# A change to a kernel

A Trainium2 kernel in raw Bass. Each change is traced through the code before it is run; then its result is given, and at the end why.

## The inputs

From the reference program:

~~~python
kernel_name = 'mk_macaron_d1_jaxref_r4_7e7b45'
_drawn_inputs = setup_inputs
def setup_inputs(seed: int=0):
    np.random.seed(seed)
    _w = jnp.asarray
    def _L0_attn_setup():
        import jax, jax.numpy as jnp
        import numpy as np
        DT = 0.01
        DAMP_MIN = 0.0005
        BATCH, SEQ, D_IN, N_STATE = (16, 512, 256, 128)
        key = jax.random.key(seed)
        k1, k2, k3, k4, k5 = jax.random.split(key, 5)
        u = jax.random.normal(k1, (BATCH, SEQ, D_IN), jnp.float32)
        A_real = jnp.minimum(jax.random.normal(k2, (N_STATE,), jnp.float32) * 0.1 - DAMP_MIN, -DAMP_MIN)
        A_imag = jax.random.normal(k3, (N_STATE,), jnp.float32)
        B = jax.random.normal(k4, (N_STATE, D_IN), jnp.float32) * 0.02
        C = jax.random.normal(k5, (D_IN, N_STATE), jnp.float32) * 0.02
        return {'u': u, 'A_real': A_real, 'A_imag': A_imag, 'B': B, 'C': C}
    _L0_attn_in = _L0_attn_setup()
    def _L0_ffn_setup():
        import jax, jax.numpy as jnp
        import numpy as np
        B, S, D, E, F = (2, 512, 256, 8, 1024)
        key = jax.random.key(seed)
        ks = jax.random.split(key, 4)
        return {'hidden_states': jax.random.normal(ks[0], (B, S, D), dtype=jnp.float32), 'Wr': jax.random.normal(ks[1], (D, E), dtype=jnp.float32) * (1.0 / np.sqrt(D)), 'W1': jax.random.normal(ks[2], (E, D, F), dtype=jnp.float32) * (1.0 / np.sqrt(D)), 'b1': jnp.zeros((E, F), dtype=jnp.float32), 'W2': jax.random.normal(ks[3], (E, F, D), dtype=jnp.float32) * (1.0 / np.sqrt(F)), 'b2': jnp.zeros((E, D), dtype=jnp.float32)}
    _L0_ffn_in = _L0_ffn_setup()
    _d = {'L0_attn_u': _L0_attn_in['u'], 'L0_attn_A_real': _L0_attn_in['A_real'], 'L0_attn_A_imag': _L0_attn_in['A_imag'], 'L0_attn_B': _L0_attn_in['B'], 'L0_attn_C': _L0_attn_in['C'], 'L0_ffn_Wr': _L0_ffn_in['Wr'], 'L0_ffn_W1': _L0_ffn_in['W1'], 'L0_ffn_b1': _L0_ffn_in['b1'], 'L0_ffn_W2': _L0_ffn_in['W2'], 'L0_ffn_b2': _L0_ffn_in['b2']}
    _x0 = _d['L0_attn_u']
    _d['L0_attn_u'] = jax.random.normal(jax.random.fold_in(jax.random.key(seed), 1), (1, 4096, 256), dtype=_x0.dtype)
    del _x0
    return _d
def setup_inputs(seed=0):
    import zlib
    import numpy as np
    out = dict(_drawn_inputs(seed))
    spreads = {'L0_ffn_b1': (0.0, 0.279), 'L0_ffn_b2': (0.0, 0.1)}
    factors = {}
    for name, (base, spread) in spreads.items():
        noise = np.random.default_rng([zlib.crc32(name.encode()), seed]).standard_normal(out[name].shape)
        drawn = base * np.exp(spread * noise) if base else spread * noise
        out[name] = jnp.asarray(drawn.astype(out[name].dtype))
    for name, factor in factors.items():
        out[name] = (out[name] * factor).astype(out[name].dtype)
    return out
~~~

## The kernel

This version passes the check below. Parts that the changes do not touch are left out, as marked.

~~~python
import math
from contextlib import ExitStack
import concourse.bass as bass
from concourse import mybir
F32 = mybir.dt.float32
F16 = mybir.dt.float16
BF16 = mybir.dt.bfloat16
I32 = mybir.dt.int32
U32 = mybir.dt.uint32
U8 = mybir.dt.uint8
ALU = mybir.AluOpType
ACT = mybir.ActivationFunctionType
AX = mybir.AxisListType.X
ABSMAX = bass.bass_isa.ReduceOp.absmax
P = 128
T = 4096
D = 256
DC = D // P
E = 8
F = 1024
FC = F // P
N = 128
NJ = T // P
CH = 512
CT = CH // P
NC = T // CH
NT = NJ + E - 1
NTE = NT + NT % 2
STEP = P // E
PAIRS = 2
RW = D + 2
NB = E + 1
GR = 8
RING = 6
EPS = 1e-5
DT = 0.01
BIG = 8192.0
SX = 2.0 ** 10
TOP = 2.0 ** 14
HB = float(D)
EXPONENT = 0x7F800000
TINY = 1e-30
WE = DC * F
WB = 2 * WE * 2
LAG = 4
NW = 2 * E
FIRST_LOW = NW - 3
COLUMNS = (NJ + 2, NT - 1)
class Chain:
    def __init__(self, engine, sem):
        self.engine, self.sem, self.n = engine, sem, 0
    def link(self, instruction):
        instruction.then_inc(self.sem, 1)
        self.n += 1
        self.engine.wait_ge(self.sem, self.n)
def macaron(nc, A):
    u, out = A["L0_attn_u"][0], A["out"][0]
    x1_dram = nc.dram_tensor("x_after_ffn1", [T, RW], F32, kind="Internal").ap()
    rec_dram = {ph: nc.dram_tensor(f"records_{ph}", [T, 4], F32, kind="Internal").ap() for ph in (1, 2)}
    x2_dram = nc.dram_tensor("x_after_ssm", [T, D], F32, kind="Internal").ap()
    ctx = ExitStack()
    with ctx:
        def sb(name, shape, dt=F32):
            return ctx.enter_context(nc.sbuf_tensor(name, shape, dt))
        def sem(name):
            return ctx.enter_context(nc.semaphore(name))
        ARENA = 15872
# ... lines 68 to 72 left out
        ident = sb("ident", [P, P])
        earlier = sb("earlier", [P, P], BF16)
# ... lines 75 to 85 left out
        b1t = sb("b1t", [P, E * FC])
# ... lines 87 to 89 left out
        rho = sb("rho", [P, 1])
        state = sb("state", [P, 2])
        wsum = sb("wsum", [P, NW])
        bound = sb("bound", [P, NW + E])
        wmag = bound[:, 0:NW]
        wscale = sb("wscale", [P, NW])
        gtop = sb("gtop", [P, 1])
        gall = sb("gall", [P, NW + E])
        xscale = sb("xscale", [P, E])
        hpow = sb("hpow", [P, E])
        hscale = sb("hscale", [P, E])
        inv1 = sb("inv1", [P, E])
        inv2 = sb("inv2", [P, E])
# ... lines 103 to 106 left out
        m2 = sb("m2", [P, NJ])
        sorti = sb("sorti", [P, NT, 3], I32)
        eid = sb("eid", [P, NT], I32)
        def view(at, *shape, dt=F32):
            size = 1
            for s in shape:
                size *= s
            words = size // 2 if dt in (F16, BF16) else size
            assert at + words <= ARENA
            a = big[:, 2 * E * WB + 4 * at:2 * E * WB + 4 * (at + words)].bitcast(dt)
            names = "abcd"[:len(shape)]
            if len(shape) == 1:
                return a
            return a.rearrange("p (" + " ".join(names) + ") -> p " + " ".join(names),
                               **{n: s for n, s in zip(names, shape)})
        xall = view(0, NC, CT, D)
        xt = [view(8192 + k * DC * CH, DC, CH) for k in range(2)]
# ... lines 124 to 127 left out
        gbc = view(12608, P)
        onesf = view(13120, P)
# ... lines 130 to 142 left out
        og = [view(6144 + k * RW, RW) for k in range(2)]
        xg = [view(8192 + k * D, D) for k in range(RING)]
        xng = [view(9728 + k * D, D) for k in range(2)]
        xts = [view(10240 + k * 256, 2, DC, P, dt=F16) for k in range(2)]
        outcols = [view(6912 + k * D, DC, P) for k in range(2)]
        xs = view(0, NJ, RW)
        uns = [view(NJ * RW + k * CT * D, CT, D) for k in range(2)]
# ... lines 150 to 158 left out
        recf = sb("recf", [P, RING, 4])
# ... lines 160 to 166 left out
        banks = ctx.enter_context(nc.psum_tensor("banks", [P, 8 * 512], F32))
        bank = [banks[:, 512 * k:512 * (k + 1)] for k in range(8)]
# ... lines 169 to 176 left out
        par_sb = sem("par_sb")
# ... lines 178 to 181 left out
        ext_t = sem("ext_t")
# ... lines 183 to 191 left out
        w_sum = sem("w_sum")
        w_sc = sem("w_sc")
        w_hi = sem("w_hi")
        w_lo = sem("w_lo")
        g_in = sem("g_in")
        owners = sem("owners")
        g_t = sem("g_t")
        g_max = sem("g_max")
        g_all = sem("g_all")
        inv_done = sem("inv_done")
        S = {}
        for ph in (1, 2):
            S[ph] = {k: sem(f"{k}_{ph}") for k in (
                "diff exps onehot counts slots vids rec_ready rec_stored vals row rowused sorted_sb sorted_all b2in xn turned "
                "xt_hi xt m1 gelu h_hi hsplit m2 o_chain o").split()}
            S[ph]["gath"] = [sem(f"gath{k}_{ph}") for k in range(RING)]
            S[ph]["scat"] = [sem(f"scat{k}_{ph}") for k in range(RING)]
        s_load = [sem(f"s_load{k}") for k in range(NC)]
# ... lines 210 to 221 left out
        def slot(q):
            return order[q]
        def width(q):
            return P if slot(q) < NJ else STEP * (NT - slot(q))
        def by_columns(q):
            return q >= 0 and COLUMNS[0] <= slot(q) < COLUMNS[1]
        def nth_by_columns(ph, q):
            return (ph - 1) * (COLUMNS[1] - COLUMNS[0]) + sum(by_columns(k) for k in range(q + 1))
        def in_slot(k):
            return len(range(k, NT, RING))
        def weight_parts(e, which):
            a = big[:, (2 * e + which) * WB:(2 * e + which + 1) * WB].bitcast(F16)
            if which == 0:
                a = a.rearrange("p (h w) -> p h w", h=2)
            else:
                a = a.rearrange("p (f h d) -> p h f d", f=FC, h=2)
            return a[:, 0], a[:, 1]
        def raw(e, which):
            a = big[:, (2 * e + which + LAG) * WB:(2 * e + which + LAG + 1) * WB].bitcast(F32)
            return a if which == 0 else a.rearrange("p (f d) -> p f d", f=FC)
        braw = view(14336, D)
        craw = view(14592, DC, N)
        b1raw = view(14848, P)[0:E * FC]
        araw = sb("araw", [P, 2])
        NPAR = 6
        BATCHES = ((0, 1), (1, 3), (3, 5), (5, NC))
        block = ctx.enter_context(nc.Block())
        @block.sync
        def _(sp):
            def load_x(c):
                sp.dma_start(xall[:, c], u_chunks[c]).then_inc(xload[c], 16)
# ... lines 253 to 258 left out
            def load_weights(n):
# ... lines 260 to 264 left out
                W = (W1, W2)[which]
# ... lines 266 to 284 left out
            def load_b2(ph):
                if ph == 1:
                    sp.wait_ge(S[ph]["sorted_sb"], 1)
                    sp.wait_ge(w_lo, FIRST_LOW + 2)
                else:
                    sp.wait_ge(s_stored[0], 16 * (NC // 2))
                    sp.wait_ge(s_sq, NC // 2)
                sp.dma_start(b2b, A["L0_ffn_b2"].rearrange("e d -> (e d)").partition_broadcast(P)) \
                    .then_inc(S[ph]["b2in"], 16)
            def store_records(ph):
                sp.wait_ge(S[ph]["rec_ready"], 1)
                sp.dma_start(rec_dram[ph].rearrange("(p j) k -> p j k", p=P), records[:]).then_inc(S[ph]["rec_stored"], 16)
            store_records(1)
            load_b2(1)
            for k in range(RING):
                sp.wait_ge(S[1]["scat"][k], 16 * in_slot(k))
            for c in range(NC):
                sp.dma_start(xs[:, c * CT:(c + 1) * CT, :], x1_chunks[c]).then_inc(s_load[c], 16)
            for c in range(NC):
                sp.wait_ge(s_x2, c + 1)
                sp.dma_start(x2_chunks[c], xs[:, c * CT:(c + 1) * CT, 0:D]).then_inc(s_stored[2 * c // NC], 16)
                if c == NC - 2:
                    load_b2(2)
            store_records(2)
            for k in range(RING):
                sp.wait_ge(S[2]["scat"][k], 16 * in_slot(k))
        @block.gpsimd
        def _(pool):
# ... lines 313 to 333 left out
            def ffn(ph, src, dst):
                s = S[ph]
                table = src
                pool.wait_ge(s["sorted_sb"], 1)
                if ph == 2:
                    for k in range(2):
                        pool.wait_ge(s_stored[k], 16 * (NC // 2))
                def fetch(q):
                    k = q % RING
                    if q >= RING:
                        pool.wait_ge(s["o"], q - RING + 1)
                    for to, source, index in ((xg[k], table, 0), (recf[:, k, :], rec_dram[ph], 1)):
                        if index == 1 and q == 0:
                            pool.wait_ge(s["sorted_all"], 1)
                            pool.wait_ge(s["rec_stored"], 16)
                        pool.indirect_dma_start(to, None, source, bass.IndirectOffsetOnAxis(
                            ap=sorti[:, slot(q), index:index + 1].bitcast(U32), axis=0)).then_inc(s["gath"][k], 16)
                def scatter(q):
                    pool.wait_ge(s["o"], q + 1)
                    pool.indirect_dma_start(dst, bass.IndirectOffsetOnAxis(ap=sorti[:, slot(q), 2:3].bitcast(U32), axis=0),
                                            og[q % 2] if ph == 1 else og[q % 2][:, 0:D], None, bounds_check=T - 1, oob_is_err=False) \
                        .then_inc(s["scat"][q % RING], 16)
                for q in range(RING):
                    fetch(q)
                for q in range(NT):
                    scatter(q)
                    if q + RING < NT:
                        fetch(q + RING)
# ... lines 362 to 373 left out
            def second_norm(of):
                chain.link(pool.tensor_scalar(m2[:, of], m2[:, of], 1.0 / D, EPS, ALU.mult, ALU.add))
                chain.link(pool.tensor_tensor(rstd[:, of], m2[:, of], mhalf[:, of], ALU.pow))
                pool.tensor_tensor(shift[:, of], nmean[:, of], rstd[:, of], ALU.mult).then_inc(s_nb2, 1)
# ... lines 378 to 402 left out
        def _(act):
# ... lines 404 to 410 left out
            def row_sums(e, which):
# ... lines 412 to 414 left out
                n = 2 * e + which
                if n:
                    act.wait_ge(w_sum, n)
                act.activation(to, src, ACT.Abs, accum_out=wsum[:, n:n + 1]).then_inc(w_sum, 1)
            def high_part(e, which):
                hi, lo = weight_parts(e, which)
                n = 2 * e + which
                act.wait_ge(w_sc, e + 1)
                if e >= 2:
                    act.wait_ge(w_lo, n - LAG + 1 if n + 1 < NW else FIRST_LOW + 1)
                act.activation(hi, raw(e, which), ACT.Copy, scale=wscale[:, n:n + 1]).then_inc(w_hi, 1)
            def odds(ph):
                act.wait_ge(S[ph]["diff"], 1)
                act.activation(rt[1], rt[0], ACT.Exp, bias=ln2[:, 0:1]).then_inc(S[ph]["exps"], 1)
# ... lines 429 to 468 left out
            def ffn(ph):
                s = S[ph]
                if ph == 2:
                    act.activation(spare[:], mhalf[:, 0:1], ACT.Gelu)
                def norm(q):
                    if q >= 2:
                        act.wait_ge(s["turned"], q - 1)
                    act.wait_ge(s["gath"][q % RING], q // RING * 32 + 32)
                    w = width(q)
                    act.activation(xng[q % 2][0:w], xg[q % RING][0:w], ACT.Identity, bias=recf[0:w, q % RING, 0:1],
                                   scale=recf[0:w, q % RING, 1:2]).then_inc(s["xn"], 1)
                experts = {}
                def high_x(q):
                    if q == 0:
                        act.wait_ge(owners, ph)
                        act.wait_ge(inv_done, 1)
                    e = experts[q] = act.value_load(eid[0:1, slot(q):slot(q) + 1], min_val=0, max_val=E - 1)
                    act.wait_ge(s["turned"], q + 1)
                    if q >= 2:
                        act.wait_ge(s["xt"], q - 1)
                        act.wait_ge(s["m1"], q * 2 - 2)
                    src = bank[6 + q % 2][:, 0:DC * P].rearrange("p (c t) -> p c t", c=DC)[:, :, 0:width(q)]
                    act.activation(xts[q % 2][:, 0, :, 0:width(q)], src, ACT.Copy, scale=xscale[:, bass.ds(e, 1)]).then_inc(s["xt_hi"], 1)
                def copy_columns(q):
                    w = width(q)
                    act.wait_ge(cols_done, nth_by_columns(ph, q))
                    src = bank[4 + q % 2][:, D:2 * D].rearrange("p (c t) -> p c t", c=DC)[:, :, 0:w]
                    act.copy(outcols[q % 2][:, :, 0:w], src).then_inc(cols_out, 1)
                norm(0)
                high_x(0)
                norm(1)
                if ph == 1:
                    act.activation(spare[:], mhalf[:, 0:1], ACT.Gelu)
                high_x(1)
                if ph == 1:
                    high_part(7, 1)
                norm(2)
                for q in range(NT):
                    e = experts[q]
                    for half in range(2):
                        act.wait_ge(s["m1"], q * 2 + half + 1)
                        if half == 0 and q >= 2:
                            act.wait_ge(s["hsplit"], q * 2 - 2)
                        for f in range(half * 4, half * 4 + 4):
                            src = bank[2 * (q % 2) + half][:, (f % 4) * P:(f % 4) * P + width(q)]
                            last = act.activation(hb[q % 2][:, f, 0:width(q)], src, ACT.Gelu,
                                                  bias=b1t[:, bass.ds(e * FC + f, 1)], scale=inv1[:, bass.ds(e, 1)])
                        last.then_inc(s["gelu"], 1)
                    if by_columns(q - 1):
                        copy_columns(q - 1)
                    if q + 2 < NT:
                        high_x(q + 2)
                    if q + 3 < NT:
                        norm(q + 3)
            ffn(1)
# ... lines 524 to 568 left out
        def _(dve):
# ... lines 570 to 598 left out
                last.then_inc(a_moments, 1)
            def weight_scales(e):
                two = slice(2 * e, 2 * e + 2)
                dve.wait_ge(w_sum, 2 * e + 2)
                link(dve.tensor_scalar(wsum[:, two], wsum[:, two], TINY, 1.0 / TOP, ALU.max, ALU.mult))
                link(dve.tensor_scalar(wmag[:, two].bitcast(I32), wsum[:, two].bitcast(I32), EXPONENT, None,
                                       ALU.bitwise_and))
                dve.reciprocal(wscale[:, two], wmag[:, two]).then_inc(w_sc, 1)
            def low_part(e, which):
                hi, lo = weight_parts(e, which)
                n = 2 * e + which
                dve.wait_ge(w_hi, n + 1)
                dve.scalar_tensor_tensor(lo, raw(e, which), wscale[:, n:n + 1], hi, ALU.mult, ALU.subtract) \
                    .then_inc(w_lo, 1)
            def parameters():
                dve.wait_ge(par_t, 1)
                for c in range(DC):
                    dve.scalar_tensor_tensor(wrc[:, c, 0:E], bank[5][:, E * FC:E * FC + E], -1.0 / D, wr[:, c, :], ALU.mult,
                                             ALU.add).then_inc(par_sb, 1)
                link(dve.tensor_copy(b1t[:], bank[5][:, 0:E * FC]))
                link(dve.tensor_reduce(bound[:, NW:NW + E], b1t[:].rearrange("p (e c) -> p e c", c=FC), AX, ALU.max,
                                       apply_absolute_value=True))
                dve.tensor_copy(bt[:], bank[4][:, 0:DC * N].rearrange("p (c n) -> p c n", c=DC))
                dve.tensor_copy(ct[:, 0:D], bank[4][:, DC * N:DC * N + D]).then_inc(par_sb, 1)
            def readout_of_x():
                dve.wait_ge(ext_t, 1)
                dve.tensor_copy(ct[:, D:D + NB], bank[7][:, 0:NB])
# ... lines 626 to 656 left out
                tmp = aa[:, part, :]
                link(dve.tensor_scalar(tmp, turn[:, col_b, :], col(15), None, ALU.mult))
                link(dve.scalar_tensor_tensor(back[:, part, :], turn[:, col_a, :], col(14), tmp, ALU.mult, how))
            def bounds_up():
                dve.wait_ge(g_t, 1)
                link(dve.tensor_reduce(gtop[0:NW + E, :], bank[7][0:NW + E, 0:P], AX, ALU.max))
                dve.tensor_scalar(gbc[0:NW + E, :], onesf[0:NW + E, :], gtop[0:NW + E, :], None, ALU.mult) \
                    .then_inc(g_max, 1)
            def product_scales():
                of = lambda t, k: t[:, 0:NW].rearrange("p (e k) -> p k e", k=2)[:, k, :]
                dve.wait_ge(g_all, 1)
                link(dve.tensor_copy(gall[:], bank[7][:, 256:256 + NW + E]))
                dve.tensor_scalar(inv1[:], of(gall, 0), 1.0 / SX, None, ALU.mult)
                link(dve.scalar_tensor_tensor(hpow[:], of(gall, 0), 2 * HB * TOP, gall[:, NW:NW + E], ALU.mult, ALU.add))
                link(dve.tensor_scalar(hpow[:].bitcast(I32), hpow[:].bitcast(I32), EXPONENT, None, ALU.bitwise_and))
                link(dve.scalar_tensor_tensor(inv2[:], of(gall, 1), 1.0 / TOP, hpow[:], ALU.mult, ALU.mult))
                link(dve.reciprocal(gall[:], gall[:]))
                link(dve.scalar_tensor_tensor(xscale[:], of(wmag, 0), SX, of(gall, 0), ALU.mult, ALU.mult))
                dve.scalar_tensor_tensor(hscale[:], of(wmag, 1), TOP, of(gall, 1), ALU.mult, ALU.mult)
                link(dve.reciprocal(hpow[:], hpow[:]))
                dve.tensor_tensor(hscale[:], hscale[:], hpow[:], ALU.mult).then_inc(inv_done, 1)
            je = lambda a: a.rearrange("p (j e) -> p j e", e=E)
            ej = lambda a: a.rearrange("p (e j) -> p e j", e=E)
            swap = lambda a: a.rearrange("p (e j) -> p j e", e=E)
# ... lines 681 to 765 left out
            def route_sorted(ph):
                s = S[ph]
                dve.wait_ge(s["rowused"], NJ // GR)
                number = bank[1][:, 0:NT]
                upper, empty, token, high = (view(12928 + NTE * k, NT) for k in range(4))
                dve.tensor_scalar(empty, number, 0.0, BIG, ALU.is_equal, ALU.mult)
                link(dve.tensor_scalar(upper, number, 0.0, None, ALU.is_gt))
                link(dve.tensor_tensor(token, number, upper, ALU.subtract))
                link(dve.scalar_tensor_tensor(token, token, float(T // 2), empty, ALU.add, ALU.add))
                dve.tensor_scalar(sorti[:, :, 0], token, float(T - 1), None, ALU.min).then_inc(s["sorted_sb"], 1)
                dve.wait_ge(s["sorted_sb"], 1)
                dve.tensor_scalar(sorti[:, :, 1], sorti[:, :, 0], P - 1, 5, ALU.bitwise_and, ALU.arith_shift_left)
                dve.tensor_copy(sorti[:, :, 2], token)
                link(dve.tensor_scalar(high.bitcast(I32), sorti[:, :, 0], 7, None, ALU.arith_shift_right))
                dve.tensor_tensor(sorti[:, :, 1], sorti[:, :, 1], high.bitcast(I32), ALU.add).then_inc(s["sorted_all"], 1)
            def ffn(ph):
# ... lines 782 to 784 left out
                def expert_of(q):
                    experts[q] = dve.value_load(eid[0:1, slot(q):slot(q) + 1], min_val=0, max_val=E - 1)
                def split_x(q):
                    w = width(q)
                    src = bank[6 + q % 2][:, 0:DC * P].rearrange("p (c t) -> p c t", c=DC)[:, :, 0:w]
                    sc = xscale[:, bass.ds(experts[q], 1)]
                    dve.wait_ge(s["xt_hi"], q + 1)
                    dve.scalar_tensor_tensor(xts[q % 2][:, 1, :, 0:w], src, sc, xts[q % 2][:, 0, :, 0:w], ALU.mult, ALU.subtract) \
                        .then_inc(s["xt"], 1)
                def split_h(q):
                    sc = hscale[:, bass.ds(experts[q], 1)]
                    if by_columns(q - 2):
                        dve.wait_ge(cols_done, nth_by_columns(ph, q - 2))
                    elif q >= 2:
                        dve.wait_ge(s["m2"], q - 1)
                    for half in range(2):
                        f = slice(4 * half, 4 * half + 4)
                        dve.wait_ge(s["gelu"], q * 2 + half + 1)
                        of = slice(0, width(q))
                        dve.tensor_scalar(hs[q % 2][:, 0, f, of], hb[q % 2][:, f, of], sc, None, ALU.mult) \
                            .then_inc(s["h_hi"], 1)
                        dve.wait_ge(s["h_hi"], q * 2 + half + 1)
                        dve.scalar_tensor_tensor(hs[q % 2][:, 1, f, of], hb[q % 2][:, f, of], sc,
                                                 hs[q % 2][:, 0, f, of], ALU.mult, ALU.subtract).then_inc(s["hsplit"], 1)
                def result(q):
                    e = experts[q]
                    if q == 0:
                        dve.wait_ge(s["b2in"], 16)
                    dve.wait_ge(s["m2"], q + 1)
                    if q >= 2:
                        dve.wait_ge(s["scat"][(q - 2) % RING], (q - 2) // RING * 16 + 16)
                    w = width(q)
                    o, acc = og[q % 2][0:w, 0:D], bank[4 + q % 2][0:w, 0:D]
                    i2 = inv2[0:w, bass.ds(e, 1)]
                    dve.scalar_tensor_tensor(o, acc, i2, b2b[0:w, bass.ds(e * D, D)], ALU.mult, ALU.add) \
                        .then_inc(s["o_chain"], 1)
                    dve.wait_ge(s["o_chain"], q + 1)
                    last = dve.scalar_tensor_tensor(o, o, recf[0:w, q % RING, 2:3], xg[q % RING][0:w], ALU.mult, ALU.add)
                    if ph == 1:
                        link(last)
                        link(dve.bn_stats(stats[0:w, q % 2, :], o))
                        last = dve.bn_aggr(og[q % 2][0:w, D:D + 2], stats[0:w, q % 2, :])
                    last.then_inc(s["o"], 1)
# ... lines 828 to 833 left out
                split_x(1)
                if ph == 1:
                    low_part(7, 1)
                split_h(0)
                for q in range(NT):
                    if q + 2 < NT:
                        split_x(q + 2)
                    if by_columns(q - 1):
                        result(q - 1)
                    if q + 1 < NT:
# ... lines 844 to 861 left out
            def scores_of_x():
                dve.wait_ge(a_lg, NC)
                link(dve.tensor_copy(logits[:], bank[6][:, 0:NJ * E].rearrange("p (j e) -> p j e", e=E)))
# ... lines 865 to 904 left out
            route_sorted(1)
            weight_scales(7)
            dve.wait_ge(w_sc, E)
            dve.sem_inc(g_in, 1)
            bounds_up()
            low_part(6, 0)
            product_scales()
            low_part(7, 0)
            ffn(1)
            both = lambda a: a.unsqueeze(1).to_broadcast([P, 2, CH])
# ... lines 915 to 976 left out
        def _(pe):
# ... lines 978 to 986 left out
            def turn_rows(src, to, done):
                for d in range(DC):
                    for i in range(CT):
                        last = pe.transpose(to[d][:, i * P:(i + 1) * P], src[:, i, d * P:(d + 1) * P], ident[:])
                last.then_inc(done, 1)
            def idle(times, to):
                for _ in range(times):
                    pe.matmul(to[:, 0:P], ident[:], iota_r[:], start=True, stop=True)
            def entry_turn(c):
                pe.wait_ge(xload[c], 16)
                if c >= 2:
                    pe.wait_ge(a_xt, c - 1)
                turn_rows(xall[:, c], bank[2 * (c % 2):2 * (c % 2) + 2], a_t)
            entry_turn(0)
            for c in range(NC):
                if c + 1 < NC:
                    entry_turn(c + 1)
                if c == 0:
                    pe.wait_ge(par_sb, DC)
                    for d in range(DC):
                        last = pe.matmul(bank[7][:, 0:NB], craw[:, d, :], wrc[:, d, :], start=(d == 0), stop=(d == DC - 1))
                    last.then_inc(ext_t, 1)
                pe.wait_ge(a_xt, c + 1)
                for i in range(CT):
                    at = (c * CT + i) * E
                    for d in range(DC):
                        last = pe.matmul(bank[6][:, at:at + E], xt[c % 2][:, d, i * P:(i + 1) * P], wrc[:, d, 0:E],
                                         start=(d == 0), stop=(d == DC - 1))
                last.then_inc(a_lg, 1)
            def largest_bounds():
                pe.wait_ge(g_in, 1)
                pe.transpose(bank[7][0:NW + E, 0:P], bound[:], ident[:]).then_inc(g_t, 1)
                pe.wait_ge(g_max, 1)
                pe.matmul(bank[7][:, 256:256 + NW + E], gbc[0:NW + E, :], ident[0:NW + E, 0:NW + E], start=True,
                          stop=True).then_inc(g_all, 1)
            def route(ph):
                s = S[ph]
                onehot = rt[3][:, 0:E * NJ // 2].bitcast(BF16)
                pe.wait_ge(s["onehot"], 1)
                if ph == 1:
                    pe.wait_ge(par_sb, 1 + DC)
                by_expert = onehot.rearrange("p (j e) -> p e j", e=E)
                counted = [bank[0][:, 256 * k:256 * k + 256].rearrange("p (e j) -> p e j", e=E) for k in range(2)]
                pe.matmul(counted[0], earlier[:], by_expert, start=True, stop=True)
                pe.matmul(counted[1], ones[:], by_expert, start=True, stop=True).then_inc(s["counts"], 1)
                if ph == 2:
                    idle(18, bank[2])
                pe.wait_ge(s["vals"], 1)
                for g in range(NJ // GR):
                    pe.wait_ge(s["row"], g + 1)
                    for j in range(GR * g, GR * g + GR):
                        last = pe.matmul(bank[1][:, 0:NTE], onerow[:, j, :], sval[:, j, :], start=(j == 0), stop=(j == NJ - 1))
                    last.then_inc(s["rowused"], 1)
                if ph == 2:
                    idle(12, bank[2])
            def ffn(ph):
                s = S[ph]
                def turn_tile(q):
                    pe.wait_ge(s["xn"], q + 1)
                    if q >= 2:
                        pe.wait_ge(s["xt"], q - 1)
                    w = width(q)
                    for d in range(DC):
                        last = pe.transpose(bank[6 + q % 2][:, d * P:d * P + w], xng[q % 2][0:w, d * P:(d + 1) * P],
                                            ident[0:w, 0:w])
                    last.then_inc(s["turned"], 1)
                def weights_of(q):
                    return pe.snap(pe.value_load(eid[0:1, slot(q):slot(q) + 1], min_val=0, max_val=E - 1) * (2 * WB))
                def product1(q, w, meanwhile=None):
                    pe.wait_ge(s["xt"], q + 1)
                    n_cols = width(q)
                    for half in range(2):
                        acc = bank[2 * (q % 2) + half]
                        if q >= 2:
                            pe.wait_ge(s["gelu"], q * 2 - 3 + half)
                        blocks = [[big[:, bass.ds(w + 2 * (wpart * WE + d * F + f * P), 2 * P)].bitcast(F16)
                                   for wpart in range(2) for d in range(DC)] for f in range(4 * half, 4 * half + 4)]
                        for block_of in blocks[0] + blocks[1] + blocks[2] + blocks[3]:
                            pe.lower_ap(block_of, for_matmul_weights=True)
                        for f, weights in enumerate(blocks):
                            n = 0
                            for wpart in range(2):
                                for d in range(DC):
                                    for xpart in range(2 - wpart):
                                        last = pe.matmul(acc[:, f * P:f * P + n_cols], weights[wpart * DC + d],
                                                         xts[q % 2][:, xpart, d, 0:n_cols], start=(n == 0), stop=(n == 5))
                                        n += 1
                        last.then_inc(s["m1"], 1)
                        if half == 0 and meanwhile is not None:
                            turn_tile(meanwhile)
                def product2(q, w):
                    of = slice(0, width(q))
                    acc = bank[4 + q % 2][of, 0:D]
                    if q >= 2:
                        pe.wait_ge(s["o_chain"], q - 1)
                    if q == 0 and ph == 1:
                        pe.wait_ge(w_lo, NW)
                    for half in range(2):
                        pe.wait_ge(s["hsplit"], q * 2 + half + 1)
                        fs = range(4 * half, 4 * half + 4)
                        parts = [[big[:, bass.ds(w + (WB + (2 * f + h) * 2 * D), 2 * D)].bitcast(F16) for h in range(2)] for f in fs]
                        for block_of in parts[0] + parts[1] + parts[2] + parts[3]:
                            pe.lower_ap(block_of)
                        for f, (high, low) in zip(fs, parts):
                            pe.matmul(acc, hs[q % 2][:, 0, f, of], high, start=(f == 0), stop=False)
                            pe.matmul(acc, hs[q % 2][:, 0, f, of], low, start=False, stop=False)
                            last = pe.matmul(acc, hs[q % 2][:, 1, f, of], high, start=False, stop=(f == FC - 1))
                    last.then_inc(s["m2"], 1)
# ... lines 1095 to 1124 left out
                for q in range(NT):
                    if q + 1 < NT:
                        w_next = weights_of(q + 1)
                    if q + 2 < NT:
                        turn_tile(q + 2)
                    if q + 1 < NT:
                        product1(q + 1, w_next)
                    if by_columns(q - 1):
# ... lines 1133 to 1136 left out
                        product2(q, w)
                    w = w_next
            route(1)
            largest_bounds()
            ffn(1)
            def turn_chunk(c):
                if c >= 1:
                    pe.wait_ge(s_uts, c)
                for i in range(CT):
                    pe.wait_ge(s_un, c * CT + i + 1)
                    for d in range(DC):
                        last = pe.transpose(bank[d][:, i * P:(i + 1) * P], uns[c % 2][:, i, d * P:(d + 1) * P], ident[:])
                    if c == 0 and i + 1 < CT:
                        idle(1, bank[2])
                last.then_inc(s_ut, 1)
                if c == 0:
                    idle(4, bank[2])
# ... lines 1154 to 1202 left out
INPUTS = ("L0_attn_u L0_attn_A_real L0_attn_A_imag L0_attn_B L0_attn_C L0_ffn_Wr L0_ffn_W1 L0_ffn_b1 L0_ffn_W2 "
          "L0_ffn_b2").split()
def kernel(**inputs):
# ... lines 1206 to 1210 left out
    aps = {name: nc.dram_tensor(name, a.shape, F32, kind="ExternalInput").ap() for name, a in arrays.items()}
    aps["out"] = nc.dram_tensor("out", (1, T, D), F32, kind="ExternalOutput").ap()
# ... lines 1213 to 1215 left out
~~~

## The check

Each version is built for the chip and then run in the instruction-level simulator with its race detector on. The run must end, and the outputs must be finite and agree with the reference within bounds. A version can fail by a data race, a semaphore race, a deadlock, NaN or inf, wrong values, a read of memory that it has not written, or a refusal by the build. The simulator fills memory that was never written with NaN and refuses most reads of bytes that still belong to an earlier tile. The race detector takes semaphore waits and drains, with what follows from them, as order. Queue order serves between TensorE's matmuls and transposes, except in the row-tile case below; on another engine it does not order a compute instruction's write after an earlier compute instruction's read, whatever the distance. It also counts as data races, when nothing orders them, two engines on one PSUM bank and 32-partition quadrant, reads included; two matmuls from different row tiles of one tiling mode into one bank and quadrant; and two Pool instructions in which different Q7 cores both read or both write the same 16 partitions, the cores being counted from each operand's start partition. A wait on an engine's compute instruction covers its earlier compute instructions. Most reads of SBUF or PSUM bytes last written under another tensor's name are refused, padding included.

## Change 1, to the kernel above

~~~diff
--- before.py
+++ after.py
@@ -35,11 +35,12 @@
 EPS = 1e-5
 DT = 0.01
 BIG = 8192.0
-SX = 2.0 ** 10
 TOP = 2.0 ** 14
-HB = float(D)
+ROOT = 2.0 ** 64
+SMALLEST = 2.0 ** -114
 EXPONENT = 0x7F800000
-TINY = 1e-30
+BY_PE = 2
+TURNS = 3
 WE = DC * F
 WB = 2 * WE * 2
 LAG = 4
@@ -90,12 +91,9 @@
         rho = sb("rho", [P, 1])
         state = sb("state", [P, 2])
         wsum = sb("wsum", [P, NW])
-        bound = sb("bound", [P, NW + E])
-        wmag = bound[:, 0:NW]
+        bound = sb("bound", [P, E])
+        wmag = sb("wmag", [P, NW])
         wscale = sb("wscale", [P, NW])
-        gtop = sb("gtop", [P, 1])
-        gall = sb("gall", [P, NW + E])
-        xscale = sb("xscale", [P, E])
         hpow = sb("hpow", [P, E])
         hscale = sb("hscale", [P, E])
         inv1 = sb("inv1", [P, E])
@@ -143,7 +141,8 @@
         og = [view(6144 + k * RW, RW) for k in range(2)]
         xg = [view(8192 + k * D, D) for k in range(RING)]
         xng = [view(9728 + k * D, D) for k in range(2)]
-        xts = [view(10240 + k * 256, 2, DC, P, dt=F16) for k in range(2)]
+        xts = [view(10240 + k * 256, 2, DC, P, dt=F16) for k in range(TURNS)]
+        xrows = [view(11008 + k * 256, 2, D, dt=F16) for k in range(2)]
         outcols = [view(6912 + k * D, DC, P) for k in range(2)]
         xs = view(0, NJ, RW)
         uns = [view(NJ * RW + k * CT * D, CT, D) for k in range(2)]
@@ -193,17 +192,15 @@
         w_sc = sem("w_sc")
         w_hi = sem("w_hi")
         w_lo = sem("w_lo")
-        g_in = sem("g_in")
+        w_all = sem("w_all")
         owners = sem("owners")
-        g_t = sem("g_t")
-        g_max = sem("g_max")
-        g_all = sem("g_all")
+        b1_sum = sem("b1_sum")
         inv_done = sem("inv_done")
         S = {}
         for ph in (1, 2):
             S[ph] = {k: sem(f"{k}_{ph}") for k in (
                 "diff exps onehot counts slots vids rec_ready rec_stored vals row rowused sorted_sb sorted_all b2in xn turned "
-                "xt_hi xt m1 gelu h_hi hsplit m2 o_chain o").split()}
+                "xt_hi xt xt_in m1 gelu h_hi hsplit m2 o_chain o").split()}
             S[ph]["gath"] = [sem(f"gath{k}_{ph}") for k in range(RING)]
             S[ph]["scat"] = [sem(f"scat{k}_{ph}") for k in range(RING)]
         s_load = [sem(f"s_load{k}") for k in range(NC)]
@@ -227,6 +224,8 @@
             return q >= 0 and COLUMNS[0] <= slot(q) < COLUMNS[1]
         def nth_by_columns(ph, q):
             return (ph - 1) * (COLUMNS[1] - COLUMNS[0]) + sum(by_columns(k) for k in range(q + 1))
+        def nth_turn(q):
+            return q - BY_PE + 1
         def in_slot(k):
             return len(range(k, NT, RING))
         def weight_parts(e, which):
@@ -239,6 +238,8 @@
         def raw(e, which):
             a = big[:, (2 * e + which + LAG) * WB:(2 * e + which + LAG + 1) * WB].bitcast(F32)
             return a if which == 0 else a.rearrange("p (f d) -> p f d", f=FC)
+        def sums(e):
+            return bank[4 + e % 2][:, 256:258]
         braw = view(14336, D)
         craw = view(14592, DC, N)
         b1raw = view(14848, P)[0:E * FC]
@@ -294,8 +295,21 @@
             def store_records(ph):
                 sp.wait_ge(S[ph]["rec_ready"], 1)
                 sp.dma_start(rec_dram[ph].rearrange("(p j) k -> p j k", p=P), records[:]).then_inc(S[ph]["rec_stored"], 16)
+            def turn_tiles(ph):
+                s = S[ph]
+                for q in range(BY_PE, NT):
+                    sp.wait_ge(s["xt"], q + 1)
+                    if q > BY_PE:
+                        sp.wait_ge(s["xt_in"], 16 * nth_turn(q - 1))
+                    if q >= TURNS:
+                        sp.wait_ge(s["m1"], 2 * (q - TURNS) + 2)
+                    w = width(q)
+                    sp.dma_start_transpose(xts[q % TURNS].rearrange("p h c t -> p (h c) t")[:, :, 0:w],
+                                           xrows[q % 2][0:w].rearrange("t h d -> t (h d)")) \
+                        .then_inc(s["xt_in"], 16)
             store_records(1)
             load_b2(1)
+            turn_tiles(1)
             for k in range(RING):
                 sp.wait_ge(S[1]["scat"][k], 16 * in_slot(k))
             for c in range(NC):
@@ -306,6 +320,7 @@
                 if c == NC - 2:
                     load_b2(2)
             store_records(2)
+            turn_tiles(2)
             for k in range(RING):
                 sp.wait_ge(S[2]["scat"][k], 16 * in_slot(k))
         @block.gpsimd
@@ -415,7 +430,7 @@
                 n = 2 * e + which
                 if n:
                     act.wait_ge(w_sum, n)
-                act.activation(to, src, ACT.Abs, accum_out=wsum[:, n:n + 1]).then_inc(w_sum, 1)
+                act.activation(to, src, ACT.Square, accum_out=wsum[:, n:n + 1]).then_inc(w_sum, 1)
             def high_part(e, which):
                 hi, lo = weight_parts(e, which)
                 n = 2 * e + which
@@ -472,23 +487,24 @@
                     act.activation(spare[:], mhalf[:, 0:1], ACT.Gelu)
                 def norm(q):
                     if q >= 2:
-                        act.wait_ge(s["turned"], q - 1)
+                        act.wait_ge(s["xt"], q - 1)
                     act.wait_ge(s["gath"][q % RING], q // RING * 32 + 32)
                     w = width(q)
-                    act.activation(xng[q % 2][0:w], xg[q % RING][0:w], ACT.Identity, bias=recf[0:w, q % RING, 0:1],
-                                   scale=recf[0:w, q % RING, 1:2]).then_inc(s["xn"], 1)
+                    shift_of, rstd_of = (recf[0:w, q % RING, k:k + 1] for k in range(2))
+                    act.activation(xng[q % 2][0:w], xg[q % RING][0:w], ACT.Identity, bias=shift_of, scale=rstd_of) \
+                        .then_inc(s["xn"], 1)
+                    if q >= BY_PE:
+                        if q - 2 >= BY_PE:
+                            act.wait_ge(s["xt_in"], 16 * nth_turn(q - 2))
+                        act.activation(xrows[q % 2][0:w, 0, :], xg[q % RING][0:w], ACT.Identity, bias=shift_of,
+                                       scale=rstd_of).then_inc(s["xt_hi"], 1)
                 experts = {}
+                def expert_of(q):
+                    experts[q] = act.value_load(eid[0:1, slot(q):slot(q) + 1], min_val=0, max_val=E - 1)
                 def high_x(q):
-                    if q == 0:
-                        act.wait_ge(owners, ph)
-                        act.wait_ge(inv_done, 1)
-                    e = experts[q] = act.value_load(eid[0:1, slot(q):slot(q) + 1], min_val=0, max_val=E - 1)
                     act.wait_ge(s["turned"], q + 1)
-                    if q >= 2:
-                        act.wait_ge(s["xt"], q - 1)
-                        act.wait_ge(s["m1"], q * 2 - 2)
                     src = bank[6 + q % 2][:, 0:DC * P].rearrange("p (c t) -> p c t", c=DC)[:, :, 0:width(q)]
-                    act.activation(xts[q % 2][:, 0, :, 0:width(q)], src, ACT.Copy, scale=xscale[:, bass.ds(e, 1)]).then_inc(s["xt_hi"], 1)
+                    act.copy(xts[q % TURNS][:, 0, :, 0:width(q)], src).then_inc(s["xt_hi"], 1)
                 def copy_columns(q):
                     w = width(q)
                     act.wait_ge(cols_done, nth_by_columns(ph, q))
@@ -503,6 +519,10 @@
                 if ph == 1:
                     high_part(7, 1)
                 norm(2)
+                act.wait_ge(owners, ph)
+                act.wait_ge(inv_done, 1)
+                for q in range(2):
+                    expert_of(q)
                 for q in range(NT):
                     e = experts[q]
                     for half in range(2):
@@ -517,7 +537,7 @@
                     if by_columns(q - 1):
                         copy_columns(q - 1)
                     if q + 2 < NT:
-                        high_x(q + 2)
+                        expert_of(q + 2)
                     if q + 3 < NT:
                         norm(q + 3)
             ffn(1)
@@ -599,10 +619,10 @@
                 last.then_inc(a_moments, 1)
             def weight_scales(e):
                 two = slice(2 * e, 2 * e + 2)
-                dve.wait_ge(w_sum, 2 * e + 2)
-                link(dve.tensor_scalar(wsum[:, two], wsum[:, two], TINY, 1.0 / TOP, ALU.max, ALU.mult))
-                link(dve.tensor_scalar(wmag[:, two].bitcast(I32), wsum[:, two].bitcast(I32), EXPONENT, None,
+                dve.wait_ge(w_all, e + 1)
+                link(dve.tensor_scalar(wmag[:, two].bitcast(I32), sums(e).bitcast(I32), 1, EXPONENT, ALU.arith_shift_right,
                                        ALU.bitwise_and))
+                link(dve.tensor_scalar(wmag[:, two], wmag[:, two], SMALLEST, ROOT / TOP, ALU.max, ALU.mult))
                 dve.reciprocal(wscale[:, two], wmag[:, two]).then_inc(w_sc, 1)
             def low_part(e, which):
                 hi, lo = weight_parts(e, which)
@@ -616,8 +636,8 @@
                     dve.scalar_tensor_tensor(wrc[:, c, 0:E], bank[5][:, E * FC:E * FC + E], -1.0 / D, wr[:, c, :], ALU.mult,
                                              ALU.add).then_inc(par_sb, 1)
                 link(dve.tensor_copy(b1t[:], bank[5][:, 0:E * FC]))
-                link(dve.tensor_reduce(bound[:, NW:NW + E], b1t[:].rearrange("p (e c) -> p e c", c=FC), AX, ALU.max,
-                                       apply_absolute_value=True))
+                dve.tensor_reduce(bound[:], b1t[:].rearrange("p (e c) -> p e c", c=FC), AX, ALU.max,
+                                  apply_absolute_value=True)
                 dve.tensor_copy(bt[:], bank[4][:, 0:DC * N].rearrange("p (c n) -> p c n", c=DC))
                 dve.tensor_copy(ct[:, 0:D], bank[4][:, DC * N:DC * N + D]).then_inc(par_sb, 1)
             def readout_of_x():
@@ -657,24 +677,15 @@
                 tmp = aa[:, part, :]
                 link(dve.tensor_scalar(tmp, turn[:, col_b, :], col(15), None, ALU.mult))
                 link(dve.scalar_tensor_tensor(back[:, part, :], turn[:, col_a, :], col(14), tmp, ALU.mult, how))
-            def bounds_up():
-                dve.wait_ge(g_t, 1)
-                link(dve.tensor_reduce(gtop[0:NW + E, :], bank[7][0:NW + E, 0:P], AX, ALU.max))
-                dve.tensor_scalar(gbc[0:NW + E, :], onesf[0:NW + E, :], gtop[0:NW + E, :], None, ALU.mult) \
-                    .then_inc(g_max, 1)
             def product_scales():
-                of = lambda t, k: t[:, 0:NW].rearrange("p (e k) -> p k e", k=2)[:, k, :]
-                dve.wait_ge(g_all, 1)
-                link(dve.tensor_copy(gall[:], bank[7][:, 256:256 + NW + E]))
-                dve.tensor_scalar(inv1[:], of(gall, 0), 1.0 / SX, None, ALU.mult)
-                link(dve.scalar_tensor_tensor(hpow[:], of(gall, 0), 2 * HB * TOP, gall[:, NW:NW + E], ALU.mult, ALU.add))
+                of = lambda k: wmag[:].rearrange("p (e k) -> p k e", k=2)[:, k, :]
+                dve.wait_ge(b1_sum, 1)
+                dve.tensor_copy(inv1[:], of(0))
+                link(dve.scalar_tensor_tensor(hpow[:], of(0), 2 * D ** 0.5 * TOP, bank[5][:, 128:128 + E], ALU.mult, ALU.add))
                 link(dve.tensor_scalar(hpow[:].bitcast(I32), hpow[:].bitcast(I32), EXPONENT, None, ALU.bitwise_and))
-                link(dve.scalar_tensor_tensor(inv2[:], of(gall, 1), 1.0 / TOP, hpow[:], ALU.mult, ALU.mult))
-                link(dve.reciprocal(gall[:], gall[:]))
-                link(dve.scalar_tensor_tensor(xscale[:], of(wmag, 0), SX, of(gall, 0), ALU.mult, ALU.mult))
-                dve.scalar_tensor_tensor(hscale[:], of(wmag, 1), TOP, of(gall, 1), ALU.mult, ALU.mult)
-                link(dve.reciprocal(hpow[:], hpow[:]))
-                dve.tensor_tensor(hscale[:], hscale[:], hpow[:], ALU.mult).then_inc(inv_done, 1)
+                link(dve.tensor_scalar(hpow[:], hpow[:], 1.0 / TOP, None, ALU.mult))
+                dve.tensor_tensor(inv2[:], of(1), hpow[:], ALU.mult)
+                dve.reciprocal(hscale[:], hpow[:]).then_inc(inv_done, 1)
             je = lambda a: a.rearrange("p (j e) -> p j e", e=E)
             ej = lambda a: a.rearrange("p (e j) -> p e j", e=E)
             swap = lambda a: a.rearrange("p (e j) -> p j e", e=E)
@@ -786,11 +797,14 @@
                     experts[q] = dve.value_load(eid[0:1, slot(q):slot(q) + 1], min_val=0, max_val=E - 1)
                 def split_x(q):
                     w = width(q)
-                    src = bank[6 + q % 2][:, 0:DC * P].rearrange("p (c t) -> p c t", c=DC)[:, :, 0:w]
-                    sc = xscale[:, bass.ds(experts[q], 1)]
                     dve.wait_ge(s["xt_hi"], q + 1)
-                    dve.scalar_tensor_tensor(xts[q % 2][:, 1, :, 0:w], src, sc, xts[q % 2][:, 0, :, 0:w], ALU.mult, ALU.subtract) \
-                        .then_inc(s["xt"], 1)
+                    if q < BY_PE:
+                        src = bank[6 + q % 2][:, 0:DC * P].rearrange("p (c t) -> p c t", c=DC)[:, :, 0:w]
+                        dve.tensor_tensor(xts[q % TURNS][:, 1, :, 0:w], src, xts[q % TURNS][:, 0, :, 0:w], ALU.subtract) \
+                            .then_inc(s["xt"], 1)
+                    else:
+                        dve.tensor_tensor(xrows[q % 2][0:w, 1, :], xng[q % 2][0:w], xrows[q % 2][0:w, 0, :], ALU.subtract) \
+                            .then_inc(s["xt"], 1)
                 def split_h(q):
                     sc = hscale[:, bass.ds(experts[q], 1)]
                     if by_columns(q - 2):
@@ -834,10 +848,11 @@
                 split_x(1)
                 if ph == 1:
                     low_part(7, 1)
+                split_x(2)
                 split_h(0)
                 for q in range(NT):
-                    if q + 2 < NT:
-                        split_x(q + 2)
+                    if q + 3 < NT:
+                        split_x(q + 3)
                     if by_columns(q - 1):
                         result(q - 1)
                     if q + 1 < NT:
@@ -905,10 +920,8 @@
             route_sorted(1)
             weight_scales(7)
             dve.wait_ge(w_sc, E)
-            dve.sem_inc(g_in, 1)
-            bounds_up()
+            product_scales()
             low_part(6, 0)
-            product_scales()
             low_part(7, 0)
             ffn(1)
             both = lambda a: a.unsqueeze(1).to_broadcast([P, 2, CH])
@@ -997,15 +1010,24 @@
                 if c >= 2:
                     pe.wait_ge(a_xt, c - 1)
                 turn_rows(xall[:, c], bank[2 * (c % 2):2 * (c % 2) + 2], a_t)
+            def sum_over_partitions(e):
+                pe.wait_ge(w_sum, 2 * e + 2)
+                if e >= 2:
+                    pe.wait_ge(w_sc, e - 1)
+                pe.matmul(sums(e), onesf, wsum[:, 2 * e:2 * e + 2], start=True, stop=True).then_inc(w_all, 1)
             entry_turn(0)
             for c in range(NC):
                 if c + 1 < NC:
                     entry_turn(c + 1)
+                if c == 4:
+                    sum_over_partitions(1)
                 if c == 0:
                     pe.wait_ge(par_sb, DC)
                     for d in range(DC):
                         last = pe.matmul(bank[7][:, 0:NB], craw[:, d, :], wrc[:, d, :], start=(d == 0), stop=(d == DC - 1))
                     last.then_inc(ext_t, 1)
+                    pe.wait_ge(par_sb, DC + 1)
+                    pe.matmul(bank[5][:, 128:128 + E], onesf, bound[:], start=True, stop=True).then_inc(b1_sum, 1)
                 pe.wait_ge(a_xt, c + 1)
                 for i in range(CT):
                     at = (c * CT + i) * E
@@ -1013,12 +1035,11 @@
                         last = pe.matmul(bank[6][:, at:at + E], xt[c % 2][:, d, i * P:(i + 1) * P], wrc[:, d, 0:E],
                                          start=(d == 0), stop=(d == DC - 1))
                 last.then_inc(a_lg, 1)
-            def largest_bounds():
-                pe.wait_ge(g_in, 1)
-                pe.transpose(bank[7][0:NW + E, 0:P], bound[:], ident[:]).then_inc(g_t, 1)
-                pe.wait_ge(g_max, 1)
-                pe.matmul(bank[7][:, 256:256 + NW + E], gbc[0:NW + E, :], ident[0:NW + E, 0:NW + E], start=True,
-                          stop=True).then_inc(g_all, 1)
+                if c == 1:
+                    sum_over_partitions(0)
+                if c == 5:
+                    sum_over_partitions(2)
+            sum_over_partitions(3)
             def route(ph):
                 s = S[ph]
                 onehot = rt[3][:, 0:E * NJ // 2].bitcast(BF16)
@@ -1031,6 +1052,9 @@
                 pe.matmul(counted[1], ones[:], by_expert, start=True, stop=True).then_inc(s["counts"], 1)
                 if ph == 2:
                     idle(18, bank[2])
+                else:
+                    for e in range(4, E - 1):
+                        sum_over_partitions(e)
                 pe.wait_ge(s["vals"], 1)
                 for g in range(NJ // GR):
                     pe.wait_ge(s["row"], g + 1)
@@ -1043,8 +1067,6 @@
                 s = S[ph]
                 def turn_tile(q):
                     pe.wait_ge(s["xn"], q + 1)
-                    if q >= 2:
-                        pe.wait_ge(s["xt"], q - 1)
                     w = width(q)
                     for d in range(DC):
                         last = pe.transpose(bank[6 + q % 2][:, d * P:d * P + w], xng[q % 2][0:w, d * P:(d + 1) * P],
@@ -1053,7 +1075,10 @@
                 def weights_of(q):
                     return pe.snap(pe.value_load(eid[0:1, slot(q):slot(q) + 1], min_val=0, max_val=E - 1) * (2 * WB))
                 def product1(q, w, meanwhile=None):
-                    pe.wait_ge(s["xt"], q + 1)
+                    if q < BY_PE:
+                        pe.wait_ge(s["xt"], q + 1)
+                    else:
+                        pe.wait_ge(s["xt_in"], 16 * nth_turn(q))
                     n_cols = width(q)
                     for half in range(2):
                         acc = bank[2 * (q % 2) + half]
@@ -1069,7 +1094,7 @@
                                 for d in range(DC):
                                     for xpart in range(2 - wpart):
                                         last = pe.matmul(acc[:, f * P:f * P + n_cols], weights[wpart * DC + d],
-                                                         xts[q % 2][:, xpart, d, 0:n_cols], start=(n == 0), stop=(n == 5))
+                                                         xts[q % TURNS][:, xpart, d, 0:n_cols], start=(n == 0), stop=(n == 5))
                                         n += 1
                         last.then_inc(s["m1"], 1)
                         if half == 0 and meanwhile is not None:
@@ -1125,8 +1150,6 @@
                 for q in range(NT):
                     if q + 1 < NT:
                         w_next = weights_of(q + 1)
-                    if q + 2 < NT:
-                        turn_tile(q + 2)
                     if q + 1 < NT:
                         product1(q + 1, w_next)
                     if by_columns(q - 1):
@@ -1137,7 +1160,7 @@
                         product2(q, w)
                     w = w_next
             route(1)
-            largest_bounds()
+            sum_over_partitions(E - 1)
             ffn(1)
             def turn_chunk(c):
                 if c >= 1:
~~~

### Trace

1. Hunks in order.
- Constants: SX, HB, TINY go; ROOT=2^64, SMALLEST=2^-114, BY_PE=2, TURNS=3 come.
- `bound` becomes [P,8], `wmag` its own tensor; gtop, gall, xscale go.
- `xts` gets 3 slots at words 10240..11008; new `xrows`, 2 slots, words 11008..11520.
- Semaphores: w_all, b1_sum, xt_in come; g_in, g_t, g_max, g_all go.
- `nth_turn(q)=q-1`; `sums(e)` is bank[4+e%2] columns 256:258.
- SP `turn_tiles`: DMA transpose xrows to xts for q=2..38 (NT=39).
- ACT `row_sums`: Abs to Square. `norm` also writes xrows high. `high_x` is a plain copy. The owners and inv_done waits move after norm(2).
- DVE `weight_scales` reads sums(e). The `bound` reduce loses its link. `product_scales` reads bank[5][128:136]. `split_x` branches, runs three ahead.
- PE `sum_over_partitions` writes banks 4/5; b1 matmul into bank 5; `largest_bounds` goes; product1 waits xt_in; turn_tile leaves the loop.

2. Unseen: the bodies of row_sums and ffn in part, the views at lines 124-142 and 150-158, where `onesf` is written, and where parameters(), weight_scales(0..6) and row_sums are called. No guess is made at them.

3. Views. xts[2] is words 10752..11008, xrows[1] ends at 11520, ARENA is 15872. Printed neighbours: xng ends at 10240, onesf starts at 13120. route_sorted uses 12928+40k, ending at 13087, below onesf. `xt` (8192..10240) does not reach them. `uns` (8256..10304) overlaps xts[0] only in the middle phase, as before. All are views of `big`, so no name change. Nothing printed overlaps.

4. The unlinked reduce into `bound`. PE reads it after `pe.wait_ge(par_sb, DC + 1)`. par_sb: two increments from the wrc loop, the third on the `ct` copy, which follows the reduce on DVE. A wait on an engine's compute instruction covers its earlier compute instructions, so 3 covers the reduce. It also covers DVE's reads of bank 5 (b1t copy) and bank 4 (bt, ct) before PE writes bank[5][128:136]. Closed. The wait is met provided parameters() does not need later PE work; its only printed wait is par_t.

5. Bank 4/5 traffic of sums(e). PE order: b1 matmul (c=0), sum0, sum1, sum2, sum3, then sum4..6 in route(1), sum7 after it. w_all counts 1..8 in order of e; `dve.wait_ge(w_all, e + 1)` matches. Reuse: sum e waits `w_sc >= e-1`, the reciprocal of weight_scales(e-2), which follows its read of the same bank. Neighbouring e use the other bank. sum0 on bank 4 comes after the par_sb>=3 wait. `start=True` on bank 5 by sums 1,3,5,7 clears written-bits, not data, so columns 128:136 stay readable. product_scales reads bank 5 after weight_scales(7), so after sum7, the last early write. The next PE write to bank 5 is product2(1), which waits on hsplit from DVE, later in DVE's queue. No conflict.

6. Cycles through the new PE waits? sum e needs w_sum>=2e+2 from ACT. sum4..6 sit between the `counts` increment and the `vals` wait. sum6 needs w_sc>=5 (weight_scales(4), needing w_all>=5, given by sum4). One cycle would come of DVE waiting on `rowused` before weight_scales(4); the position of weight_scales(4) is unseen. For e=7: DVE route_sorted(1) needs rowused, given in route(1); weight_scales(7) needs w_all 8, given right after route(1), needing w_sc>=6. No printed cycle.

7. DVE neighbours in product_scales. weight_scales links both wmag writes; `dve.wait_ge(w_sc, E)` precedes. hpow's three writes are linked; inv2 and hscale only read hpow. inv_done on the reciprocal covers inv1 and inv2 for ACT. DVE's own reads: hscale is read in split_h(0) after `gelu>=1`, which ACT raises after waiting inv_done>=1; inv2 later still. The first stt has one PSUM input, legal. Shift right with bitwise_and pairs two bit operations, like route_sorted's pair.

8. Values. For S=m·2^k, bits>>1 masked gives exponent field floor((k+127)/2); times 2^64 it is 2^(floor((k+127)/2)-63), which is sqrt(S) rounded to between 0.7 and 1.4 of it. W1: S≈1024·256/256=1024, k is 9 or 10, result 32; wmag=2^-9; weights of 0.3 scale to 150 in fp16. W2: S≈256, k 7 or 8, result 16, wmag=2^-10. The sum over all partitions makes the scale uniform, so inv1=wmag undoes it with x unscaled. hpow: 2^-9·32·2^14=1024 plus about 128·0.5, masked to 1024, over TOP 2^-4; hscale=16; inv2=wmag1·hpow undoes both. x low parts near 2^-12 or smaller fall into fp16 subnormals, error 2^-25 absolute. Finite and accurate.

9. xt_hi and xt counts. ACT raises xt_hi: high_x(0)=1, high_x(1)=2, norm(2)=3, norm(q)=q+1. split_x(q) waits q+1 and raises xt to q+1. xt_hi covers the earlier xng write on ACT. norm(q) overwrites xng[q%2] after `xt >= q-1`: split_x(q-2) done; for q=2,3 that follows xt_hi, which follows `turned`, so PE's transposes are covered. xg reuse by fetch(q+6) waits o>=q+1, which follows product1(q), xt_in, xt, xt_hi. Banks 6/7: ACT copy then DVE read, ordered by xt_hi.

10. xrows and xts. norm(4) writes xrows[0] high after `xt_in >= 16*nth_turn(2)=16`, the transpose of tile 2; the DVE low write inherits this through xt_hi. norm(38) waits 16·35, tile 36. Tiles 2 and 3 are first writers of their slots. SP: q=2 waits xt>=3, writes xts[2]; q=3 waits xt>=4, xt_in>=16, m1>=2 (product1(0) finished with xts[0]); q=38 waits m1>=72, product1(35), slot 2. Only one transpose is in flight, so each multiple of 16 has one meaning, as the Trainium skill's "DMA: Bandwidth & Descriptors" page requires. Increments from transpose q+1 follow xt>=q+2; PE's wait for 16·(q-1) may be passed later by more, which is monotone.

11. Deadlock in ffn. PE trip q: product1(q+1) needs transpose q+1, hence split_x(q+1), m1>=2q-2. DVE: split_x(2), split_h(0), then trip q opens with split_x(q+3), needing norm(q+3), which ACT issues after gelu(q), needing product1(q), and xt_in of tile q+1, needing m1 of q-2. None needs product2 or result. In phase 1, norm(2) follows high_part(7,1), needing w_lo>=14; DVE gives low_part(7,1) before split_x(2), in consistent order. SP reaches turn_tiles(1) after load_b2(1): `w_lo >= 15`. high_part(7,1) runs once w_lo reaches 14, so 15 arrives at the latest with low_part(7,1), before any need of xt_in. turn_tiles(2) follows store_records(2). No cycle.

12. Legality of the transpose. The same DMA page asks for HWDGE, SBUF destination, 2-byte dtype, partition multiple of 16, 32-byte alignment. SP, F16, SBUF: met. Widths: 128, or 16·(39-slot) = 112..16. Byte offsets are 2·E·WB + 4·10240 + 1024k, blocks of 256 bytes: aligned. Source [w,512], destination [128,4,w]; block h·2+c maps to features c·128 of half h, matching (h d). Only rows 0:w are read, all written. Remaining transposing DMAs: none printed.

13. Weighing. No printed line yields a fault. Risks: builder handling of the 3-D transpose destination, unseen order of weight_scales and of the onesf write, unseen views near 10752..11520. The riskiest new access is the DMA overwrite of xts[q%3], closed by `sp.wait_ge(s["m1"], 2 * (q - TURNS) + 2)`. The version is expected to pass.

Verdict before the run: it passes the check (chance of passing: 62 in 100).

### Result

The version passed the check.

## Why change 1 passed

A near version failed with a data race:

~~~text
PsumBankConflict: PSUM bank conflict (core 0): PE WRITE(banks) and the earlier DVE READ(banks) both use PSUM bank 7, partitions 0-31, and nothing orders them: the earlier instruction is DVE instruction #66 and engine PE is only synchronized with DVE instructions through #23.
Prior Instruction I-7795 : DVE TensorCopy wait:S[ext_t]>=1 out=[dt.float32@ct_set+256:[[265, 128], [1, 9]]] in=[dt.float32@banks_set+3584:[[4096, 128], [1, 9]]] 
[cut]
~~~

From that version to this one:

~~~diff
--- before.py
+++ after.py
@@ -240,5 +240,5 @@
             return a if which == 0 else a.rearrange("p (f d) -> p f d", f=FC)
         def sums(e):
-            return bank[7 if e % 2 == 0 else 5][:, 256:258]
+            return bank[4 + e % 2][:, 256:258]
         braw = view(14336, D)
         craw = view(14592, DC, N)
~~~

The delicate spot is `sum_over_partitions(0)`. It waits only on `w_sum` from ScalarE, because the `w_sc` wait starts at `e >= 2`. Its PSUM bank must therefore already be free of VectorE reads.

`sums(e)` puts it in `bank[4]`. The earlier printed VectorE reads of that bank are the `bt` and `ct[:, 0:D]` copies, and the latter gives the third `par_sb` increment. TensorE has passed `pe.wait_ge(par_sb, DC + 1)` at `c == 0`, before the sum at `c == 1`. The sum for expert 1 has no `w_sc` wait either; the same `par_sb` wait covers the printed earlier VectorE reads of `bank[5]`. From `e == 2` on, a sum waits for `w_sc >= e - 1`, which follows the previous sum's reader in its bank.

The near version put even experts in bank 7. The message names the read: wait `ext_t>=1`, `banks_set+3584` (7·512), 9 columns into `ct_set+256`. That is `dve.tensor_copy(ct[:, D:D + NB], bank[7][:, 0:NB])`, which raises no printed semaphore. The message is cut before naming the write, but the diff changes only the bank of the sums, so it is the sum for an even expert, and expert 0's comes first.

Columns 256:258 and 0:9 are disjoint, which does not help. By the check, and by the Trainium skill's "PSUM — Partial Sum Buffer" page, two engines collide per bank and quadrant whatever the addresses. Message and page agree. That read stands in the passing version too, where no sum goes to bank 7; the old `largest_bounds` write there waited on `g_in`. Chip behaviour: not run.

The trace in hindsight. The forecast was right. Steps 4 and 5 decided it: "sum0 on bank 4 comes after the par_sb>=3 wait".

Step 8 is false in "near 2^-12 or smaller fall into fp16 subnormals": these begin below 2^-14.

Step 11 is false in "None needs product2 or result": `norm(q + 3)` waits on `gath`, and from tile 6 on `fetch(q + 3)` waits for `o >= q - 2`, which is `result(q - 3)`.

Steps 3, 6 and 11 rested on left-out views and call order. The pass settles, in the simulator, the 3-D transpose destination, the `onesf` write, the order of `weight_scales` and the words 10752..11520.

To carry over. When a change adds a small matmul into spare columns of a PSUM bank already in use, list every other engine's earlier access to that bank and find the wait that orders the new write after each; disjoint columns give no protection. Check the first trips above all, where the reuse wait is skipped.
